# A change to a kernel

A Trainium2 kernel in raw Bass. Each change is traced through the code before it is run; then its result is given, and at the end why.

## The inputs

From the reference program:

~~~python
kernel_name = 'mk_decoder_postln_d2_seqx_r4_39d455'
~~~

The reference program's inputs, by name, type and shape:

~~~text
x: float32 [8, 256, 256]
ctx_768: float32 [8, 77, 192]
L0_attn_W_in: float32 [1024, 256]
L0_attn_conv_w: float32 [512, 4]
L0_attn_conv_b: float32 [512]
L0_attn_W_xproj: float32 [544, 512]
L0_attn_D: float32 [512]
L0_attn_W_out: float32 [256, 512]
L0_xattn_Wq: float32 [256, 1024]
L0_xattn_Wk: float32 [192, 1024]
L0_xattn_Wv: float32 [192, 1024]
L0_xattn_Wo: float32 [1024, 256]
L0_xattn_bo: float32 [256]
L0_ffn_w12: float32 [8, 512, 256]
L0_ffn_w3: float32 [8, 256, 256]
L0_ffn_shared_w1: float32 [1024, 256]
L0_ffn_shared_w2: float32 [1024, 256]
L0_ffn_shared_w3: float32 [256, 1024]
L0_ffn_router_w: float32 [8, 256]
L0_ffn_expert_bias: float32 [8]
L1_attn_w_qkv: float32 [768, 256]
L1_attn_w_out: float32 [256, 256]
L1_attn_b_out: float32 [256]
L1_xattn_Wq: float32 [256, 1024]
L1_xattn_Wk: float32 [192, 1024]
L1_xattn_Wv: float32 [192, 1024]
L1_xattn_Wo: float32 [1024, 256]
L1_xattn_bo: float32 [256]
L1_ffn_g_info: float32 [12, 2, 256]
L1_ffn_W_qkv: float32 [256, 768]
L1_ffn_W_proj: float32 [256, 256]
L1_ffn_b_proj: float32 [256]
~~~

## The kernel

This version passes the check below. Parts that the changes do not touch are left out, as marked.

~~~python
from contextlib import ExitStack
from itertools import chain
import numpy as np
import concourse.bass as bass
from concourse import mybir
F32 = mybir.dt.float32
F32R = mybir.dt.float32r
BF16 = mybir.dt.bfloat16
F16 = mybir.dt.float16
LIFT = float(10 * np.log(2.0))
ALU = mybir.AluOpType
ACT = mybir.ActivationFunctionType
AX = mybir.AxisListType
RMAX = bass.bass_isa.ReduceOp.max
P = 128
B, S, D, CK, CD = 8, 256, 256, 77, 192
# ... lines 17 to 21 left out
A = slice(None)
# ... lines 23 to 35 left out
    at, out = 0, {}
# ... lines 37 to 42 left out
P1, N1 = places(LAY1)
P1F, N1F = places(LAY1F)
PR, NR = places(LAYR)
PC, NC_ = places(LAYC)
# ... lines 47 to 50 left out
    def at(self, *step):
        return self.sem, self.value[step]
    def up(self, *step):
        self.n += 1
        assert self.value[step] == self.n, (step, self.n)
        return self.sem
# ... lines 57 to 62 left out
def pair_of(t, pl, name, c):
    return part(t[0], pl, name, c), part(t[1], pl, name, c)
def cols(t, *idx):
    return tuple(v[idx] for v in t)
def mm3(pe, o, l, r, start, stop):
    pe.matmul(o, l[0], r[0], start=start, stop=False)
    pe.matmul(o, l[0], r[1], start=False, stop=False)
    return pe.matmul(o, l[1], r[0], start=False, stop=stop)
def pause(n):
    for _ in range(n):
        yield
def beside(gens):
    gens = list(gens)
    while gens:
        for g in list(gens):
            try:
                next(g)
                yield
            except StopIteration:
                gens.remove(g)
def together(gens):
    for _ in beside(gens):
        pass
def program(nc, x_in, ctx_in, w0_in, w0f_in, wu_in, wr_in, w1_in, w1f_in, const_in, out, keep):
    es = ExitStack()
    with es:
        def sb(name, n, dt=F32, scope=es):
            return scope.enter_context(nc.sbuf_tensor(name, [P, n], dt))
        def sem(name):
            return es.enter_context(nc.semaphore(name))
# ... lines 93 to 105 left out
        vm, vmi, mhalf, lift = (part(cst, PC, n) for n in ("vm", "vmi", "half", "lift"))
        streams = []
        for i in range(2):
# ... lines 109 to 111 left out
            st.ps = es.enter_context(nc.psum_tensor(f"ps{i}", [P, 2048], F32))
# ... lines 113 to 115 left out
        def work(scope, phase, nf, nr):
            for st in streams:
                st.m[phase] = sb(f"m{phase}{st.i}", nf, F32, scope)
                st.r[phase] = sb(f"r{phase}{st.i}", nr, F32R, scope)
        def bank(st, i, n=512):
            return st.ps[:, 512 * i:512 * i + n]
        def pair(st, i):
            return st.ps[:, 1024 * i:1024 * (i + 1)]
# ... lines 124 to 130 left out
        w1, w1_raw = weights("w1", N1, phw)
        w1f = sb("w1f", N1F, F32, phw)
        ph2 = ExitStack()
        work(ph2, 2, 1024, 2048)
        xTall = tuple(sb(f"xTall{i}", 4096, F32R, ph2)[:, :].rearrange("p (k n) -> p k n", k=2) for i in range(2))
        gates = sb("gates", 128, F32, ph2)
        raw = sb("raw", 2 * UW, F32, ph2)
        uw = [tuple(sb(f"uw{i}{j}", UW, F32R, ph2) for j in range(2)) for i in range(2)]
        wr = sb("wr", NR, F32, ph2)
# ... lines 140 to 146 stand in the diff
        work(ph4, 4, 13168, 8432)
        onesr_t = sb("onesr", P, F32R, ph4)
        onesr = onesr_t[:, :]
        for st in streams:
            st.diag = sb(f"diag{st.i}", 128, F32R, ph4)
        ph4.close()
        d_cst, d_ctx, d_w0f, d_kv, d_wr, d_w1f, d_w1, d_wp, d_out = (
            sem(f"d_{n}") for n in ("cst", "ctx", "w0f", "kv", "wr", "w1f", "w1", "wp", "out"))
# ... lines 155 to 159 left out
        LN = ["add", "bs0", "bs1", "ba", "ln"]
# ... lines 161 to 174 left out
        G4 = range(4)
        XPE = ["v0", "v1", "k0", "k1", "xT", "q0", "q1", "s0", "s1", "s2", "s3", "t0", "t1", "o0", "t2", "o1", "t3", "o2", "o3", "y"]
        XACT = ["v0", "v1", "k0", "k1", "xT", "q0", "q1", "e0", "e1", "e2", "e3", "t0", "t1", "o0", "t2", "o1", "t3", "o2", "o3"]
        XDVE = ["xT", "m0", "u0", "m1", "u1", "n0", "r0", "m2", "u2", "n1", "r1", "m3", "u3", "n2", "r2", "n3", "r3", "o0", "o1", "o2", "o3", *LN]
        def xpool(L, b):
# ... lines 180 to 188 stand in the diff
            return [s for k in range(max(map(len, rows))) for r in rows if k < len(r) for s in r[k]]
        def a_rounds(i):
            pe = [[f"mx{i}{j}{g}"] for j, g in JG] + [[f"tr{i}"]] + [[]] * i
            ac = [[]] * 4 + [[f"Tr{i}"]] + [[]] * i
            dv = [[f"nm{i}{j}{g}"] for j, g in JG] + [[]] + [[]] * i
            for g in G4:
                pe += [[f"s{i}{g}"], [], [f"o{i}{g}"]]
# ... lines 196 to 205 stand in the diff
        M_PE = [[[f"mx{i}{j}{g}"] for j, g in JG] + [[f"tr{i}"]] for i in range(2)]
        M_ACT = [[[]] * 4 + [[f"Tr{i}"]] for i in range(2)]
        M_DVE = [[[f"nm{i}{j}{g}"] for j, g in JG] for i in range(2)]
        W_R = [tuple(r[5 + i:] for r in a_rounds(i)) for i in range(2)]
# ... lines 210 to 248 left out
        for st in streams:
            i, bs = st.i, st.batches
            st.l0_pe = Signal(sem(f"l0_pe{i}"), steps(["xT", "xb", "z", "proj", "bc", "y"], bs))
            st.l0_act = Signal(sem(f"l0_act{i}"), steps(["xT", "xb", "z", "xc", "xr", "B", "abs", "exp", "ln", "y"], bs))
            st.l0_dve = Signal(sem(f"l0_dve{i}"), steps(["z0", "xT", *CONV, "xr", "Bc", "g", "sp", "dl", "yf", "y", *LN], bs))
# ... lines 254 to 260 left out
            st.moe_pe = Signal(sem(f"moe_pe{i}"), [(b, "xT") for b in bs] + moe_pe())
            st.gate_pe = Signal(sem(f"gate_pe{i}"), [(b, "sc") for b in bs])
            st.moe_act = Signal(sem(f"moe_act{i}"), [(b, "xT") for b in bs] + [(*t, s) for t in MOE for s in ("silu", "hi")])
# ... lines 264 to 268 left out
            st.a_pe = Signal(sem(f"a_pe{i}"), steps(A1PE, bs))
            st.a_act = Signal(sem(f"a_act{i}"), steps(A1ACT, bs))
            st.a_dve = Signal(sem(f"a_dve{i}"), steps(A1DVE, bs))
            st.a_pool = Signal(sem(f"a_pool{i}"), steps(["z0", "z", "bias", "ve", "rs"], bs))
            st.q_pe = Signal(sem(f"q_pe{i}"), steps(["xT", "qkv"], bs))
            st.q_act = Signal(sem(f"q_act{i}"), steps(["xT", "c0", "c1", "c2"], bs))
            st.q_dve = Signal(sem(f"q_dve{i}"), steps(["xT", "sq", "qg", "dq", "gq", "sc", "sim"], bs))
            st.q_pool = Signal(sem(f"q_pool{i}"), steps(["bias", "pow"], bs))
            st.f_pe = Signal(sem(f"f_pe{i}"), ffn_steps("pe", bs))
            st.f_act = Signal(sem(f"f_act{i}"), [("bd0",), *ffn_steps("act", bs)])
# ... lines 279 to 285 stand in the diff
        def c4(v):
            return v.rearrange("p (c n) -> p c n", c=4)
        def l0_views(st):
            v = Stream()
# ... lines 290 to 292 left out
            v.xr = tuple(c4(r[:, 1024 * i:1024 * (i + 1)]) for i in (0, 1))
            v.yr = tuple(c4(r[:, 1024 * i:1024 * (i + 1)]) for i in (2, 3))
            v.win, v.wxp, v.wout = pair_of(w0, P0, "win", 2), pair_of(w0, P0, "wxp", 4), pair_of(w0, P0, "wout", 4)
            v.cv = part(w0f, P0F, "conv", 4)
            return v
        def x_views(st, L):
            v = Stream()
            phase = 3 if L else 1
            m, r = st.m[phase], st.r[phase]
            v.V = m[0:CK, 0:1024]
            v.Kf = m[:, 1024:2256]
            v.K = v.Kf.rearrange("p (c n) -> p c n", c=8)
# ... lines 305 to 312 stand in the diff
            v.wq, v.wo, v.bo = pair_of(w, pl, "wq", 2), pair_of(w, pl, "wo", 8), part(wf, plf, "bo")
            wkv = part(wf, plf, "wkv", 3)
# ... lines 315 to 336 stand in the diff
            m, r, n = st.m[4], st.r[4], b // 2 % 2
            v.qp = m[:, 0:2048].rearrange("p (j h n) -> p j h n", j=2, h=16)
            v.kp = m[:, 2048:4096].rearrange("p (j h n) -> p j h n", j=2, h=16)
            v.vas = [m[:, a:a + 816].bitcast(BF16).rearrange("p (k h i n) -> p k h i n", k=2, h=16, i=3) for a in (4096, 4912)]
            v.va = v.vas[n]
            v.qx = m[0:32, 5728:6752].rearrange("p (h n) -> p h n", h=16)
            v.rawf = m[:, 6752:8288]
            v.raw = k2(v.rawf)
            px = ctxT[:, 512 * st.i:512 * st.i + 512]
            v.pxf, v.pxh, v.pxl = px[:, 0:256], px[:, 256:384].bitcast(F16), px[:, 384:512].bitcast(F16)
# ... lines 347 to 360 left out
        def half_of(st, v, i):
            h = Stream()
            h.i, h.va, h.o = i, v.va[:, :, 8 * i:8 * i + 8, :, :], v.o[:, :, 128 * i:128 * i + 128]
            h.qp, h.kp = (w[:, :, 8 * i:8 * i + 8, :] for w in (v.qp, v.kp))
            h.qT, h.kT = (w[:, 4 * i:4 * i + 4, :] for w in (v.qT, v.kT))
            h.pf, h.ph, h.pl = v.p[i]
            h.s3 = st.sm[:, 64 + 80 * i:132 + 80 * i].rearrange("p (j a n) -> p j a n", j=2, a=2)
            h.rc = st.sm[:, 224 + 4 * i:228 + 4 * i].rearrange("p (j a) -> p j a", j=2)
            return h
# ... lines 370 to 374 left out
        wao, wfq, wfp = pair_of(w1, P1, "wqkv", 2), pair_of(w1, P1, "fqkv", 2), pair_of(wp, {"p": (0, 512)}, "p", 2)
        def ln_room(st, room=None):
# ... lines 377 to 453 left out
        def _(pe):
            def tp(o, i, n=128):
                return pe.transpose(o, i, ident[0:n, 0:n])
# ... lines 457 to 462 left out
            def l0(st, b):
# ... lines 464 to 469 left out
                xT = xT_of(st, 1)
# ... lines 471 to 504 left out
            def xattn(st, b, L):
                v, sig, act_, dve_ = x_views(st, L), st.x_pe[L], st.x_act[L], st.x_dve[L]
                mix_dve = st.a_dve if L else st.l0_dve
                xT = xT_of(st, 3 if L else 1)
# ... lines 509 to 561 left out
                def weigh_values(g):
                    for hh in range(4):
                        h = 4 * g + hh
                        r = 64 * (hh % 2)
                        m = pe.matmul(bank(st, 2 + g % 2)[r:r + 64, 256 * (hh // 2):256 * (hh // 2) + 256], v.V[:, 64 * h:64 * h + 64], v.PT[g % 2][:, 256 * hh:256 * hh + 256], start=True, stop=True)
                    m.then_inc(sig.up(b, f"o{g}"), 1)
# ... lines 568 to 664 left out
            def qkv(st, b, w, sig, dve_):
                xT = xT_of(st, 3)
# ... lines 667 to 674 left out
            def turn(st, hv, s, step):
                i = hv.i
                for c in range(4):
                    for j in range(2):
                        m = tp(pair(st, i)[:, c * 256 + j * 128:c * 256 + (j + 1) * 128], s[:, j, 2 * c:2 * c + 2, :].rearrange("p h n -> p (h n)"))
                m.then_inc(step, 1)
            def maxima(st, b, hv, K, sig, act_, dve_, ready, also=()):
                i, qT, kT = hv.i, hv.qT, hv.kT
# ... lines 683 to 699 left out
            def weigh(st, b, hv, K, sig, act_, dve_, vok, front=None, guard=None):
                i, qT, kT = hv.i, hv.qT, hv.kT
# ... lines 702 to 704 left out
                for g in G4:
                    if g:
                        pe.wait_ge(*dve_.at(b, f"s3{i}{g - 1}"))
                        if g == 1 and front is not None:
                            pe.wait_ge(*act_.at(front, f"Tk{i}"))
                        if g == 2 and front is not None:
                            pe.wait_ge(*act_.at(front, f"Tq{i}"))
# ... lines 712 to 723 left out
                    if front is not None and g < 2:
                        pe.wait_ge(*act_.at(front, f"{('Tk', 'Tq')[g]}{i}"))
# ... lines 726 to 737 left out
            def project(st, b, v, w, sig, dve_):
                for c in range(2):
                    for j in range(2):
                        m = tp(bank(st, 0)[:, c * 256 + j * 128:c * 256 + (j + 1) * 128], v.o[:, j, c * 128:(c + 1) * 128])
                m.then_inc(sig.up(b, "oT"), 1)
                yield
                pe.wait_ge(*dve_.at(b, "oT"))
                for j in range(2):
                    for c in range(2):
# ... lines 747 to 752 stand in the diff
                if b >= 2:
# ... lines 754 to 780 stand in the diff
                turn_x(st, b, st.q_pe)
                qkv(st, b, wfq, st.q_pe, st.q_dve)
                yield
                yield
            def second(st):
                for b in st.batches:
# ... lines 787 to 793 stand in the diff
                v, sig, act_, dve_ = f_views(st, b), st.f_pe, st.f_act, st.f_dve
                hs = [half_of(st, v, i) for i in range(2)]
                yield
                pe.wait_ge(*dve_.at(b, "xq"))
                for i in range(2):
# ... lines 799 to 802 left out
                    turn(st, hs[i], hs[i].kp, sig.up(b, f"tk{i}"))
                    yield
                for i in range(2):
                    if b >= 2:
                        pe.wait_ge(*act_.at(b - 2, f"e{i}1"))
                    else:
                        pe.wait_ge(*act_.at(b, f"Tk{i}"))
# ... lines 810 to 851 left out
            def fa(st, b):
# ... lines 853 to 858 left out
                hs = [half_of(st, v, i) for i in range(2)]
# ... lines 860 to 876 left out
        def _(act):
            def copy(o, i):
                return act.activation(o, i, ACT.Copy)
# ... lines 880 to 1002 left out
            def weights1():
# ... lines 1004 to 1011 left out
                copy(wp[0][:, :], wp_raw[:, :]).then_inc(w1s["hi"].up("wp"), 1)
                yield
            def gating(st):
                for n, b in enumerate(st.batches):
# ... lines 1016 to 1018 left out
                    act.activation(st.sm[:, 32:48], bank(st, 1)[:, 0:16], ACT.Tanh, scale=0.5).then_inc(st.gate_act.up(b, "th"), 1)
# ... lines 1020 to 1023 left out
            def stack(q, qp, kp, sig, b):
                for j in range(2):
                    qh = qp[:, j, :, 0:32].rearrange("p h (a n) -> p h a n", a=2).bitcast(F32R)
                    copy(qh, q[:, j, 0:16, :].unsqueeze(2).to_broadcast([P, 16, 2, 16]))
                    kh = kp[:, j, :, 0:64].rearrange("p h (a n) -> p h a n", a=2)[:, :, :, 0:16].bitcast(F32R)
                    copy(kh, q[:, j, 16:32, :].unsqueeze(2).to_broadcast([P, 16, 2, 16])).then_inc(sig.up(b, f"st{j}"), 1)
            def turned(st, b, i, d, sig, pe_, step):
                act.wait_ge(*pe_.at(b, "t" + step[1:]))
                copy(d.rearrange("p c n -> p (c n)"), pair(st, i)).then_inc(sig.up(b, step), 1)
            def maxima(st, b, hv, sig, pe_):
                yield from pause(4)
                turned(st, b, hv.i, hv.qT, sig, pe_, f"Tr{hv.i}")
                yield
            def weigh(st, b, hv, scale, sig, pe_, dve_, before=None):
                i = hv.i
                yield from pause(i)
                for g in G4:
                    act.wait_ge(*pe_.at(b, f"s{i}{g}"))
                    if g:
                        act.wait_ge(*pe_.at(b, f"o{i}{g - 1}"))
                    elif before is not None:
                        act.wait_ge(*pe_.at(before, f"o{i}3"))
                    act.activation(hv.ph.rearrange("p (a n) -> p a n", a=2), pair(st, i).rearrange("p (a n) -> p a n", a=2), ACT.Exp, scale=scale, bias=lift)
                    act.activation(hv.pf, pair(st, i).rearrange("p (a n) -> p a n", a=2), ACT.Exp, scale=scale, bias=lift).then_inc(sig.up(b, f"e{i}{g}"), 1)
                    yield from pause(3)
            def project(st, b, v, sig, pe_):
                act.wait_ge(*pe_.at(b, "oT"))
# ... lines 1051 to 1056 stand in the diff
                    act.wait_ge(*st.q_dve.at(b - 2, "sim"))
                    act.wait_ge(d_kp[st.i], 16 * (b // 2))
# ... lines 1059 to 1080 stand in the diff
                act.wait_ge(*st.x_dve[1].at(b, "ln"))
                turned_x(st, b, xT_of(st, 3)[0], pe_, sig)
                qkv = k2(st.m[3][:, 1024:2560])
                act.wait_ge(*pe_.at(b, "qkv"))
                for j in range(2):
                    copy(qkv[:, j, 0:512], bank(st, 2 + j)).then_inc(sig.up(b, f"c{j}"), 1)
                copy(qkv[:, :, 512:768], k2(bank(st, 1))).then_inc(sig.up(b, "c2"), 1)
                yield
                yield
            def second(st):
                for b in st.batches:
# ... lines 1092 to 1098 stand in the diff
                act.activation(bdf[:, 0:128], ident, ACT.Copy, scale=0.0)
                act.activation(bdf[:, 128:240], ident[:, 0:112], ACT.Copy, scale=0.0).then_inc(st.f_act.up("bd0"), 1)
            copy(onesr, ones).then_inc(onesr_ok.up("onesr"), 1)
            def front(st, b):
                v, sig, pe_, dve_ = f_views(st, b), st.f_act, st.f_pe, st.f_dve
                hs = [half_of(st, v, i) for i in range(2)]
# ... lines 1105 to 1116 left out
                act.wait_ge(*dve_.at(b, "tl"))
                copy(v.va[:, :, :, 0, 0:16], vraw).then_inc(sig.up(b, "vh"), 1)
                act.wait_ge(*dve_.at(b, "vr"))
                copy(v.va[:, :, :, 1, 0:16], vraw).then_inc(sig.up(b, "vm"), 1)
# ... lines 1121 to 1123 left out
            def register_maxima(st, b, v):
# ... lines 1125 to 1129 left out
                src = bank(st, 0)[:, 0:256].rearrange("p (c n) -> p c n", c=8)
                copy(v.bd[0:64, :, 0:8], src[0:64, :, 0:8])
                copy(v.bd[64:128, :, 8:16], src[64:128, :, 0:8]).then_inc(sig.up(b, "bd"), 1)
                yield from pause(4)
            def registers(st, b, v):
# ... lines 1135 to 1139 left out
                act.activation(v.pxf, bank(st, 0)[:, 0:256], ACT.Exp, scale=0.25, bias=lift).then_inc(sig.up(b, "re"), 1)
                yield
                yield
            def fa(st, b):
# ... lines 1144 to 1147 left out
                hs = [half_of(st, v, i) for i in range(2)]
# ... lines 1149 to 1161 left out
        def _(dve):
            def tt(o, a, b_, op):
                return dve.tensor_tensor(o, a, b_, op)
# ... lines 1165 to 1170 left out
            def reduce(o, i, op, **kw):
                return dve.tensor_reduce(o, i, AX.X, op, **kw)
# ... lines 1173 to 1175 left out
            def layernorm(st, b, sig, pool_, ps=None, room=None):
                xb = xb_of(b)
                s6, mv, rs = ln_room(st, room)
                if ps is not None:
                    tt(xb, ps, xb, ALU.add).then_inc(sig.up(b, "add"), 1)
                    dve.wait_ge(*sig.at(b, "add"))
                for j in range(2):
                    dve.bn_stats(s6[:, j, :], xb[:, j, :]).then_inc(sig.up(b, f"bs{j}"), 1)
                for j in range(2):
                    dve.wait_ge(*sig.at(b, f"bs{j}"))
                    g = dve.bn_aggr(mv[:, j, :], s6[:, j, :])
                g.then_inc(sig.up(b, "ba"), 1)
                yield
                dve.wait_ge(*pool_.at(b, "rs"))
                for j in range(2):
                    n = ts(xb[:, j, :], xb[:, j, :], mv[:, j, 0:1], rs[:, j:j + 1], ALU.subtract, ALU.mult)
                n.then_inc(sig.up(b, "ln"), 1)
# ... lines 1193 to 1238 left out
            def xattn(st, b, L):
# ... lines 1240 to 1244 left out
                def shift(u):
                    dve.wait_ge(*pe_.at(b, f"s{u}"))
                    src = pair(st, u % 2).rearrange("p (a n) -> p a n", a=2)[:, :, 0:308].rearrange("p a (h n) -> p a h n", h=4)
                    mx = v.mx[u].rearrange("p (a h) -> p a h", a=2)
# ... lines 1249 to 1322 left out
            def gating(st):
                sm, sig = st.sm, st.moe_dve
# ... lines 1325 to 1360 left out
            tt(gsq, gvec, gvec, ALU.mult).then_inc(gsum.up("sq"), 1)
            dve.wait_ge(*gsum.at("sq"))
            reduce(gg, gsq.rearrange("p (h n) -> p h n", h=16), ALU.add).then_inc(gsum.up("gg"), 1)
            def stack(q, qp, kp, sig, act_, b):
                for j in range(2):
                    dve.wait_ge(*act_.at(b, f"st{j}"))
                    tt(qp[:, j, :, 32:48].bitcast(F32R), q[:, j, 0:16, :], qp[:, j, :, 0:16], ALU.subtract)
                    t = tt(kp[:, j, :, 16:32].bitcast(F32R), q[:, j, 16:32, :], kp[:, j, :, 0:16], ALU.subtract)
                t.then_inc(sig.up(b, "tl"), 1)
            def maxima(st, b, hv, sig, pe_, turned_at):
                i = hv.i
                dve.wait_ge(*turned_at)
                for j, g in JG:
                    dve.wait_ge(*pe_.at(b, f"mx{i}{j}{g}"))
                    reduce(hv.qp[:, j, 4 * g:4 * g + 4, 48].rearrange("p (c a) -> p a c", a=2),
                           pair(st, i).rearrange("p (a c n) -> p a c n", a=2, c=2), ALU.max, negate=True).then_inc(sig.up(b, f"nm{i}{j}{g}"), 1)
                    yield
                yield
            def weigh(st, b, hv, sig, pe_, act_):
# ... lines 1380 to 1382 left out
                for g in G4:
                    yield
                    dve.wait_ge(*act_.at(b, f"e{i}{g}"))
                    tt(pl, hv.pf, ph, ALU.subtract).then_inc(sig.up(b, f"pl{i}{g}"), 1)
# ... lines 1387 to 1389 left out
                    reduce(hv.s3.rearrange("p j a n -> p (j a) n"), ob, ALU.add).then_inc(sig.up(b, f"s3{i}{g}"), 1)
                    dve.wait_ge(*sig.at(b, f"s3{i}{g}"))
                    dve.reciprocal(hv.rc, hv.s3[:, :, :, 16]).then_inc(sig.up(b, f"rc{i}{g}"), 1)
                    dve.wait_ge(*sig.at(b, f"rc{i}{g}"))
                    tt(hv.o[:, :, 32 * g:32 * g + 32].rearrange("p j (a n) -> p j a n", a=2), hv.s3[:, :, :, 0:16],
                       hv.rc.unsqueeze(3).to_broadcast([P, 2, 2, 16]), ALU.mult).then_inc(sig.up(b, f"on{i}{g}"), 1)
                    yield
            def project(st, b, v, sig, pe_, act_, pool_, bias):
                dve.wait_ge(*act_.at(b, "oT"))
                tt(v.oT[1], k2(bank(st, 0)), v.oT[0].bitcast(F32), ALU.subtract).then_inc(sig.up(b, "oT"), 1)
                yield
# ... lines 1401 to 1434 stand in the diff
                qq, dq = k2(st.sm[:, 32:64]), k2(st.sm[:, 64:96])
                turned_x(st, b, xT_of(st, 3), act_, sig)
                yield
                dve.wait_ge(*act_.at(b, "c1"))
                qv = qkv[:, :, 0:256]
                tt(sq, qv, qv, ALU.mult).then_inc(sig.up(b, "sq"), 1)
                tt(qg, qv, gvec.unsqueeze(1).to_broadcast([P, 2, 256]), ALU.mult).then_inc(sig.up(b, "qg"), 1)
                dve.wait_ge(*sig.at(b, "qg"))
                reduce(qq, sq.rearrange("p j (h n) -> p j h n", h=16), ALU.add)
                reduce(dq, qg.rearrange("p j (h n) -> p j h n", h=16), ALU.add).then_inc(sig.up(b, "dq"), 1)
                dve.wait_ge(*sig.at(b, "dq"))
                dve.wait_ge(*gsum.at("gg"))
                tt(qq, qq, gg.unsqueeze(1).to_broadcast([P, 2, 16]), ALU.mult).then_inc(sig.up(b, "gq"), 1)
                dve.wait_ge(*st.q_pool.at(b, "pow"))
                tt(dq, dq, qq, ALU.mult).then_inc(sig.up(b, "sc"), 1)
                dve.wait_ge(*sig.at(b, "sc"))
                reduce(sim[:, 2 * b:2 * b + 2], dq, ALU.add).then_inc(sig.up(b, "sim"), 1)
                yield
            def second(st):
                for b in st.batches:
                    yield from a1(st, b)
                    yield from xattn(st, b, 1)
                    yield from fq(st, b)
            together([*[second(st) for st in streams], *[chain(*[norm_only(st, b) for b in st.batches[1:]]) for st in streams]])
            last_q(dve)
            ts(sim, sim, 1.0 / 16.0, None, ALU.mult).then_inc(pick.up(0), 1)
            dve.wait_ge(*pick.at(0))
            tt(tmp16, sim, vm, ALU.mult).then_inc(pick.up(1), 1)
            dve.wait_ge(*pick.at(1))
            stt(tmpb, vmi, -BIG, tmp16, ALU.mult, ALU.add)
            stt(tmp16, vmi, BIG, tmp16, ALU.mult, ALU.add).then_inc(pick.up(2), 1)
            dve.wait_ge(*pick.at(2))
            reduce(ext[:, 0:1], tmpb, ALU.max)
            reduce(ext[:, 1:2], tmp16, ALU.min, negate=True).then_inc(pick.up(3), 1)
            dve.wait_ge(*pick_all.at("max"))
            tt(den, ext2[:, 0:1], ext2[:, 1:2], ALU.add)
            ts(tmp16, sim, ext2[:, 1:2], None, ALU.add).then_inc(pick.up(4), 1)
            dve.wait_ge(*pick.at(4))
            ts(den, den, 0.9, None, ALU.mult).then_inc(pick.up(5), 1)
# ... lines 1474 to 1546 left out
            def fa(st, b):
# ... lines 1548 to 1553 left out
                hs = [half_of(st, v, i) for i in range(2)]
# ... lines 1555 to 1573 left out
        def _(pool):
# ... lines 1575 to 1583 left out
            def layernorm(st, b, dve_, sig, room=None):
                s6, mv, rs = ln_room(st, room)
                pool.wait_ge(*dve_.at(b, "ba"))
                pool.tensor_scalar(rs, mv[:, :, 1], EPS, None, ALU.add).then_inc(sig.up(b, "ve"), 1)
                pool.wait_ge(*sig.at(b, "ve"))
                pool.tensor_tensor(rs, rs, mhalf[:, 0:2], ALU.pow).then_inc(sig.up(b, "rs"), 1)
                yield
# ... lines 1591 to 1630 left out
            def split_unit(n):
                i = n % 2
                pool.wait_ge(*unit["hi"].at(n))
                pool.tensor_tensor(uw[i][1][:, :], raw[:, UW * i:UW * (i + 1)], uw[i][0][:, :].bitcast(F32), ALU.subtract).then_inc(unit["lo"].up(n), 1)
            split_unit(0)
            split_unit(1)
            def moe(st):
                hf = st.m[2][:, 0:1024]
                for turn, (n, k) in enumerate(MOE):
# ... lines 1640 to 1642 left out
                    pool.tensor_tensor(st.r[2][:, 1024:2048], hf, st.r[2][:, 0:1024].bitcast(F32), ALU.subtract).then_inc(st.moe_pool.up(n, k, "lo"), 1)
                    yield
                yield
            def weights1():
                yield
                yield
                for a in range(0, N1, 960):
                    pool.wait_ge(*w1s["hi"].at(a))
                    pool.tensor_tensor(w1[1][:, a:a + 960], w1_raw[:, a:a + 960], w1[0][:, a:a + 960].bitcast(F32), ALU.subtract).then_inc(w1s["lo"].up(a), 1)
# ... lines 1652 to 1654 left out
                pool.tensor_tensor(wp[1][:, :], wp_raw[:, :], wp[0][:, :].bitcast(F32), ALU.subtract).then_inc(w1s["lo"].up("wp"), 1)
                yield
            together([*[moe(st) for st in streams], weights1()])
            def norm_only(st, b):
                yield from layernorm(st, b, st.n_dve, st.n_pool, n_room(st))
                yield
            together([norm_only(st, st.batches[0]) for st in streams])
            last_moe(pool)
            pool.wait_ge(d_w1f, 16)
            def a1(st, b):
                v, sig = a_views(st), st.a_pool
# ... lines 1666 to 1679 stand in the diff
                sig = st.q_pool
                qq = k2(st.sm[:, 32:64])
                pool.wait_ge(*st.x_dve[1].at(b, "ln"))
                add_bias(st, b, part(w1f, P1F, "fb"), st.q_pe, sig)
                yield
                pool.wait_ge(*st.q_dve.at(b, "gq"))
                pool.tensor_tensor(qq, qq, k2(mhalf), ALU.pow).then_inc(sig.up(b, "pow"), 1)
                yield
            def second(st):
                for b in st.batches:
                    yield from a1(st, b)
                    yield from xattn(st, b, 1)
                    yield from fq(st, b)
            together([*[second(st) for st in streams], *[chain(*[norm_only(st, b) for b in st.batches[1:]]) for st in streams]])
            last_q(pool)
            for st in streams:
                v, sig = f_views(st, st.i), st.f_pool
                pool.memset(v.qp[:, :, :, 48:64], 0.0)
                pool.memset(v.kp[:, :, :, 48:64], 0.0).then_inc(sig.up("z"), 1)
# ... lines 1699 to 1702 left out
                pool.memset(v.kp[:, :, :, 48:49], 1.0).then_inc(sig.up("clean"), 1)
# ... lines 1704 to 1729 left out
def kernel(**inputs):
# ... lines 1731 to 1746 left out
    s1 = a["L0_ffn_shared_w1"].T.reshape(2, P, 4, 256)
    s2 = a["L0_ffn_shared_w2"].T.reshape(2, P, 4, 256)
    s12 = np.concatenate([s1, s2], 3).transpose(2, 0, 1, 3)
    s3 = a["L0_ffn_shared_w3"].T.reshape(4, 2, P, 256)
    up = np.concatenate([w12, s12], 0).transpose(2, 0, 1, 3).reshape(P, NU, 1024)
# ... lines 1752 to 1754 left out
    w1 = np.concatenate([rows(a["L1_attn_w_qkv"].T), rows(a["L1_attn_w_out"].T), rows(a["L1_xattn_Wq"]), rows(a["L1_xattn_Wo"]),
# ... lines 1756 to 1767 left out
    args = [nc.dram_tensor(k, v.shape, F32, kind="ExternalInput").ap() for k, v in arrays.items()]
    args.append(nc.dram_tensor("out_dram", (B * S, D), F32, kind="ExternalOutput").ap())
    args.append(nc.dram_tensor("keep_dram", (B, P, 1536), F32, kind="Internal").ap())
# ... lines 1771 to 1773 left out
~~~

## The check

Each version is built for the chip and then run in the instruction-level simulator with its race detector on. The run must end, and the outputs must be finite and agree with the reference within bounds. A version can fail by a data race, a semaphore race, a deadlock, NaN or inf, wrong values, a read of memory that it has not written, or a refusal by the build. The simulator fills memory that was never written with NaN and refuses most reads of bytes that still belong to an earlier tile. The race detector takes semaphore waits and drains, with what follows from them, as order. Queue order serves between TensorE's matmuls and transposes, except in the row-tile case below; on another engine it does not order a compute instruction's write after an earlier compute instruction's read, whatever the distance. It also counts as data races, when nothing orders them, two engines on one PSUM bank and 32-partition quadrant, reads included; two matmuls from different row tiles of one tiling mode into one bank and quadrant; and two Pool instructions in which different Q7 cores both read or both write the same 16 partitions, the cores being counted from each operand's start partition. A wait on an engine's compute instruction covers its earlier compute instructions. Most reads of SBUF or PSUM bytes last written under another tensor's name are refused, padding included.

## Change 1, to the kernel above

~~~diff
--- before.py
+++ after.py
@@ -140,7 +140,7 @@
         rwr = tuple(sb(f"rwr{j}", 16, F32R, ph2) for j in range(2))
         ph2.close()
         ph3 = ExitStack()
-        work(ph3, 3, 6960, 5120)
+        work(ph3, 3, 8192, 4096)
         ph3.close()
         phw.close()
         ph4 = ExitStack()
@@ -180,9 +180,11 @@
             return [*(["kz"] if L or b < 2 else []), "bias", "p0", "p1", "p2", "p3", "ve", "rs"]
         def steps(names, batches, *head):
             return [(*head, b, s) for b in batches for s in names]
-        A1PE = ["xT", "qkv", "tq1", "tq0", "tk1", "tk0"]
-        A1ACT = ["xT", "st0", "st1", "vh", "vm", "Tq1", "Tq0", "Tk1", "Tk0"]
-        A1DVE = ["xT", "c", "a0", "t0", "a1", "t1", "tl", "vr", "vl"]
+        MX, EXP = [f"mx{c}" for c in G4], [f"e{u}" for u in range(8)]
+        SPE = ["s0", "s1", "s2", "o0", "s3", "s4", "o1", "s5", "s6", "o2", "s7", "o3"]
+        A1PE = ["xT", "qkv", "tk", "tq", *MX, "t2", *SPE, "t3", "oT", "y"]
+        A1ACT = ["xT", "va", "Tk", "Tq", "T2", *EXP, "oT"]
+        A1DVE = ["xT", "c", "a0", "t0", "a1", "t1", *[f"nm{c}" for c in G4], *[f"ot{c}" for c in G4], "rc", "on", "oT", *LN]
         JG = [(j, g) for j in range(2) for g in range(2)]
         def turns(parts, lags):
             rows = [[[]] * lag + p for p, lag in zip(parts, lags)]
@@ -196,10 +198,6 @@
                 ac += [[f"e{i}{g}"], [], []]
                 dv += [[], [f"pl{i}{g}"], [f"s3{i}{g}", f"rc{i}{g}", f"on{i}{g}"]]
             return pe, ac, dv
-        AR = [a_rounds(i) for i in range(2)]
-        A1PE = A1PE + turns([r[0] for r in AR], (0, 0)) + ["oT", "y"]
-        A1ACT = A1ACT + turns([r[1] for r in AR], (0, 0)) + ["oT"]
-        A1DVE = A1DVE + turns([r[2] for r in AR], (0, 0)) + ["oT", *LN]
         F_PE = [[], ["tk0"], ["tk1"], ["tq0"], ["tq1"]]
         F_ACT = [["st0", "st1"], ["Tk0"], ["Tk1"], ["vh", "vm", "Tq0"], ["Tq1"]]
         F_DVE = [["z", "tl", "f", "qx", "xq"], [], [], ["vr", "vl"], []]
@@ -279,7 +277,7 @@
             st.f_dve = Signal(sem(f"f_dve{i}"), ffn_steps("dve", bs))
             st.f_pool = Signal(sem(f"f_pool{i}"), [("z",), ("clean",), *steps(["ve", "rs"], bs)])
         def xT_of(st, phase):
-            a = 3072 if phase == 1 else 0
+            a = 0 if phase == 4 else 3072
             return tuple(st.r[phase][:, a + 512 * i:a + 512 * (i + 1)].rearrange("p (k n) -> p k n", k=2) for i in range(2))
         def k2(v):
             return v.rearrange("p (k n) -> p k n", k=2)
@@ -305,8 +303,7 @@
             v.QT = m[:, 2256:4304].rearrange("p (c n) -> p c n", c=8)
             v.PT = [m[0:CK, 2256 + 1024 * i:3280 + 1024 * i] for i in range(2)]
             v.Pf = [m[:, 4304 + 616 * u:4920 + 616 * u] for u in range(4)]
-            a = 1024 if L else 0
-            v.OT = tuple(r[:, a + 2048 * i:a + 2048 + 2048 * i].rearrange("p (c n) -> p c n", c=8) for i in range(2))
+            v.OT = tuple(r[:, 2048 * i:2048 + 2048 * i].rearrange("p (c n) -> p c n", c=8) for i in range(2))
             v.mx, v.rc = ([st.sm[:, a + 8 * u:a + 8 * u + 8] for u in range(4)] for a in (32, 64))
             v.at = (0, 2, 3, 1) if L else (0, 1, 2, 3)
             w, pl, wf, plf = (w1, P1, w1f, P1F) if L else (w0, P0, w0f, P0F)
@@ -315,22 +312,21 @@
             v.kw = [(wkv[:, 0, :], 0), (wkv[:, 2, :], B * CP)]
             v.vw = [(wkv[:, 1, :], 0), (wkv[:, 2, :], 2 * B * CP)]
             return v
+        def attn_views(v, st, m, r, p, o):
+            v.QK = m[:, 0:2048].rearrange("p (j h n) -> p j h n", j=2, h=32)
+            v.qT, v.kT = (m[:, a:a + 1024].rearrange("p (c n) -> p c n", c=4) for a in (2048, 3072))
+            v.P = [m[:, a:a + 1024] for a in (p, p + 1024, p + 2048)]
+            v.OT = m[:, o:o + 1024].rearrange("p (c n) -> p c n", c=4)
+            v.o = k2(m[:, o + 1024:o + 1536])
+            v.oT = tuple(k2(r[:, 512 * i:512 * (i + 1)]) for i in range(2))
+            v.rc = st.sm[:, 64:96].rearrange("p (j h) -> p j h", j=2)
         def a_views(st):
             v = Stream()
             m, r = st.m[3], st.r[3]
-            v.qp = m[:, 0:2048].rearrange("p (j h n) -> p j h n", j=2, h=16)
-            v.kp = m[:, 2048:4096].rearrange("p (j h n) -> p j h n", j=2, h=16)
-            v.va = m[:, 4096:4912].bitcast(BF16).rearrange("p (k h i n) -> p k h i n", k=2, h=16, i=3)
-            v.qT, v.kT = (r[:, a:a + 2048].rearrange("p (c n) -> p c n", c=8) for a in (1024, 3072))
-            v.oT = tuple(k2(r[:, 1024 + 512 * i:1536 + 512 * i]) for i in range(2))
-            v.o = k2(m[:, 4912:5424])
-            v.t1 = m[:, 4912:5936].rearrange("p (j h n) -> p j h n", j=2, h=32)
-            v.t2 = m[:, 5936:6448].rearrange("p (h n) -> p h n", h=32)
-            v.vf = m[:, 6448:6960].rearrange("p (k h n) -> p k h n", k=2, h=16)
-            v.p = []
-            for i in range(2):
-                q, k = (w[:, :, 8 * i:8 * i + 8, :].rearrange("p j h n -> p j (h n)") for w in (v.qp, v.kp))
-                v.p.append((k, q[:, 0, :].bitcast(F16), q[:, 1, :].bitcast(F16)))
+            attn_views(v, st, m, r, 5120, 0)
+            v.va = m[:, 4096:5120].rearrange("p (k h n) -> p k h n", k=2, h=16)
+            v.t1 = m[:, 5120:6144].rearrange("p (j h n) -> p j h n", j=2, h=32)
+            v.t2 = m[:, 6144:6656].rearrange("p (h n) -> p h n", h=32)
             return v
         def f_views(st, b):
             v = Stream()
@@ -747,6 +743,60 @@
                         m = mm3(pe, bank(st, 1)[:, j * 256:(j + 1) * 256], cols(v.oT, A, c, slice(j * 128, (j + 1) * 128)), cols(w, A, c), c == 0, c == 1)
                 m.then_inc(sig.up(b, "y"), 1)
                 yield
+            def turn_heads(st, o, v, h0, step):
+                for c in range(4):
+                    for j in range(2):
+                        m = tp(o[:, c * 256 + j * 128:c * 256 + (j + 1) * 128], v.QK[:, j, h0 + 4 * c:h0 + 4 * c + 4, :].rearrange("p h n -> p (h n)"))
+                m.then_inc(step, 1)
+            def maxima_of(st, b, v, sig, dve_):
+                for c in range(4):
+                    if c:
+                        pe.wait_ge(*dve_.at(b, f"nm{c - 1}"))
+                    for j in range(2):
+                        for a in range(4):
+                            r = 32 * a
+                            m = pe.matmul(bank(st, a)[:, 256 * j:256 * j + 256], v.qT[r:r + 32, c, 128 * j:128 * j + 128], v.kT[r:r + 32, c, :], start=True, stop=True)
+                    m.then_inc(sig.up(b, f"mx{c}"), 1)
+                    yield
+                pe.wait_ge(*dve_.at(b, "nm3"))
+            def attend(st, b, v, sig, act_, dve_, first):
+                def weigh_values(c):
+                    pe.wait_ge(*act_.at(b, f"e{2 * c + 1}"))
+                    if c > 1:
+                        pe.wait_ge(*dve_.at(b, f"ot{c - 2}"))
+                    for k in range(2):
+                        for a in range(4):
+                            w = v.P[(2 * c + a // 2) % 3].rearrange("p (a k n) -> p a k n", a=2, k=2)
+                            m = pe.matmul(bank(st, 2 + c % 2)[32 * a:32 * a + 32, 0:256], v.va[:, k, 4 * c + a, :], w[:, a % 2, k, :], start=k == 0, stop=k == 1)
+                    m.then_inc(sig.up(b, f"o{c}"), 1)
+                for u in range(8):
+                    pe.wait_ge(*(act_.at(b, f"e{u - 1}") if u else first))
+                    for k in range(2):
+                        for a in range(2):
+                            r = 64 * (u % 2) + 32 * a
+                            m = pe.matmul(bank(st, a)[:, 256 * k:256 * k + 256], v.kT[r:r + 32, u // 2, 128 * k:128 * k + 128], v.qT[r:r + 32, u // 2, :], start=True, stop=True)
+                    m.then_inc(sig.up(b, f"s{u}"), 1)
+                    if u and u % 2 == 0:
+                        weigh_values(u // 2 - 1)
+                    yield
+                weigh_values(3)
+            def turn_out(st, b, v, sig):
+                for c in range(4):
+                    for j in range(2):
+                        m = tp(bank(st, j)[:, 128 * c:128 * c + 128], v.OT[:, c, 128 * j:128 * j + 128])
+                m.then_inc(sig.up(b, "t3"), 1)
+            def project_out(st, b, v, w, sig, dve_):
+                for c in range(2):
+                    for j in range(2):
+                        m = tp(bank(st, 2)[:, c * 256 + j * 128:c * 256 + (j + 1) * 128], v.o[:, j, c * 128:(c + 1) * 128])
+                m.then_inc(sig.up(b, "oT"), 1)
+                yield
+                pe.wait_ge(*dve_.at(b, "oT"))
+                for j in range(2):
+                    for c in range(2):
+                        m = mm3(pe, bank(st, 1)[:, j * 256:(j + 1) * 256], cols(v.oT, A, c, slice(j * 128, (j + 1) * 128)), cols(w, A, c), c == 0, c == 1)
+                m.then_inc(sig.up(b, "y"), 1)
+                yield
             def a1(st, b):
                 v, sig, act_, dve_ = a_views(st), st.a_pe, st.a_act, st.a_dve
                 pe.wait_ge(*st.n_dve.at(b, "ln"))
@@ -754,27 +804,27 @@
                     pe.wait_ge(*st.q_dve.at(b - 2, "sim"))
                     pe.wait_ge(*st.q_act.at(b - 2, "c2"))
                 turn_x(st, b, sig)
+                yield
                 qkv(st, b, wao, sig, dve_)
-                yield from pause(3)
-                pe.wait_ge(*dve_.at(b, "tl"))
+                yield
+                yield
+                pe.wait_ge(*dve_.at(b, "t1"))
                 pe.wait_ge(*st.a_pool.at(b, "z"))
-                hs = [half_of(st, v, i) for i in range(2)]
-                turn(st, hs[1], hs[1].qp, sig.up(b, "tq1"))
-                yield
-                pe.wait_ge(*dve_.at(b, "vr"))
-                turn(st, hs[0], hs[0].qp, sig.up(b, "tq0"))
-                yield
-                pe.wait_ge(*act_.at(b, "Tq1"))
-                turn(st, hs[1], hs[1].kp, sig.up(b, "tk1"))
-                yield
-                pe.wait_ge(*act_.at(b, "Tq0"))
-                turn(st, hs[0], hs[0].kp, sig.up(b, "tk0"))
-                yield
-                yield from beside([chain(maxima(st, b, hv, 49, sig, act_, dve_, act_.at(b, f"Tk{hv.i}")),
-                                         weigh(st, b, hv, 49, sig, act_, dve_, dve_.at(b, "vl"))) for hv in hs])
-                for i in range(2):
-                    pe.wait_ge(*dve_.at(b, f"on{i}3"))
-                yield from project(st, b, v, pair_of(w1, P1, "wao", 2), sig, dve_)
+                pe.wait_ge(*act_.at(b, "va"))
+                turn_heads(st, pair(st, 0), v, 16, sig.up(b, "tk"))
+                turn_heads(st, pair(st, 1), v, 0, sig.up(b, "tq"))
+                yield
+                pe.wait_ge(*act_.at(b, "Tq"))
+                yield from maxima_of(st, b, v, sig, dve_)
+                turn_heads(st, pair(st, 1), v, 0, sig.up(b, "t2"))
+                yield
+                yield from attend(st, b, v, sig, act_, dve_, act_.at(b, "T2"))
+                yield
+                pe.wait_ge(*dve_.at(b, "ot3"))
+                turn_out(st, b, v, sig)
+                yield
+                pe.wait_ge(*dve_.at(b, "on"))
+                yield from project_out(st, b, v, pair_of(w1, P1, "wao", 2), sig, dve_)
                 yield
             def fq(st, b):
                 pe.wait_ge(*st.x_dve[1].at(b, "ln"))
@@ -787,7 +837,7 @@
                     yield from a1(st, b)
                     yield from xattn(st, b, 1)
                     yield from fq(st, b)
-            together([*[second(st) for st in streams], *[pause(6) for st in streams]])
+            together([second(st) for st in streams])
             last_q(pe)
             pe.wait_ge(*onesr_ok.at("onesr"))
             def front(st, b):
@@ -1051,6 +1101,19 @@
                 copy(v.oT[0], k2(bank(st, 0))).then_inc(sig.up(b, "oT"), 1)
                 yield
                 yield
+            def attend(st, b, v, sig, pe_):
+                for u in range(8):
+                    act.wait_ge(*pe_.at(b, f"s{u}"))
+                    if u > 2:
+                        act.wait_ge(*pe_.at(b, f"o{(u - 3) // 2}"))
+                    act.activation(v.P[u % 3], pair(st, 0), ACT.Exp, scale=0.25).then_inc(sig.up(b, f"e{u}"), 1)
+                    yield
+            def turned_heads(st, b, o, i, sig, pe_, step):
+                act.wait_ge(*pe_.at(b, "t" + step[1:]))
+                copy(o.rearrange("p c n -> p (c n)"), pair(st, i)).then_inc(sig.up(b, step), 1)
+            def project_out(st, b, v, sig, pe_):
+                act.wait_ge(*pe_.at(b, "oT"))
+                copy(v.oT[0], k2(bank(st, 2))).then_inc(sig.up(b, "oT"), 1)
             def a1(st, b):
                 v, sig, pe_, dve_ = a_views(st), st.a_act, st.a_pe, st.a_dve
                 if b >= 2:
@@ -1059,22 +1122,22 @@
                 turned_x(st, b, xT_of(st, 3)[0], pe_, sig)
                 yield
                 yield
-                act.wait_ge(*dve_.at(b, "t1"))
-                stack(v.t1, v.qp, v.kp, sig, b)
-                yield
+                act.wait_ge(*pe_.at(b, "qkv"))
                 act.wait_ge(*st.a_pool.at(b, "z"))
-                copy(v.va[:, :, :, 0, 0:16], bank(st, 1).rearrange("p (k h n) -> p k h n", k=2, h=16)).then_inc(sig.up(b, "vh"), 1)
-                act.wait_ge(*dve_.at(b, "vr"))
-                copy(v.va[:, :, :, 1, 0:16], v.vf).then_inc(sig.up(b, "vm"), 1)
-                hs = [half_of(st, v, i) for i in range(2)]
-                for i in (1, 0):
-                    turned(st, b, i, hs[i].qT, sig, pe_, f"Tq{i}")
-                    yield
-                for i in (1, 0):
-                    turned(st, b, i, hs[i].kT, sig, pe_, f"Tk{i}")
-                    yield
-                yield from beside([chain(maxima(st, b, hv, sig, pe_), weigh(st, b, hv, 0.25, sig, pe_, dve_)) for hv in hs])
-                yield from project(st, b, v, sig, pe_)
+                copy(v.va[:, :, :, 0:16], bank(st, 1).rearrange("p (k h n) -> p k h n", k=2, h=16)).then_inc(sig.up(b, "va"), 1)
+                yield
+                turned_heads(st, b, v.kT, 0, sig, pe_, "Tk")
+                turned_heads(st, b, v.qT, 1, sig, pe_, "Tq")
+                yield
+                yield from pause(4)
+                turned_heads(st, b, v.qT, 1, sig, pe_, "T2")
+                yield
+                yield from attend(st, b, v, sig, pe_)
+                yield
+                yield
+                project_out(st, b, v, sig, pe_)
+                yield
+                yield
                 yield
             def fq(st, b):
                 sig, pe_ = st.q_act, st.q_pe
@@ -1092,7 +1155,7 @@
                     yield from a1(st, b)
                     yield from xattn(st, b, 1)
                     yield from fq(st, b)
-            together([*[second(st) for st in streams], *[pause(6) for st in streams]])
+            together([second(st) for st in streams])
             last_q(act)
             for st in streams:
                 bdf = st.r[4][:, 0:240]
@@ -1401,34 +1464,59 @@
                 dve.wait_ge(*pe_.at(b, "y"))
                 dve.wait_ge(*bias)
                 yield from layernorm(st, b, sig, pool_, k2(bank(st, 1)))
+            def maxima_of(st, b, v, sig, pe_):
+                for c in range(4):
+                    dve.wait_ge(*pe_.at(b, f"mx{c}"))
+                    reduce(v.QK[:, :, 4 * c:4 * c + 4, 16].rearrange("p j a -> p a j"), st.ps[:, :].rearrange("p (a j n) -> p a j n", a=4, j=2),
+                           ALU.max, negate=True).then_inc(sig.up(b, f"nm{c}"), 1)
+                    yield
+            def out_of(st, b, v, sig, pe_, c):
+                dve.wait_ge(*pe_.at(b, f"o{c}"))
+                dve.tensor_copy(v.OT[:, c, :], bank(st, 2 + c % 2)[:, 0:256]).then_inc(sig.up(b, f"ot{c}"), 1)
+            def divide(st, b, v, sig, pe_):
+                dve.wait_ge(*pe_.at(b, "t3"))
+                src = pair(st, 0).rearrange("p (j h n) -> p j h n", j=2, h=16)
+                dve.reciprocal(v.rc, src[:, :, :, 16]).then_inc(sig.up(b, "rc"), 1)
+                dve.wait_ge(*sig.at(b, "rc"))
+                tt(v.o.rearrange("p j (h n) -> p j h n", h=16), src[:, :, :, 0:16], v.rc.unsqueeze(3).to_broadcast([P, 2, 16, 16]), ALU.mult).then_inc(sig.up(b, "on"), 1)
+            def project_out(st, b, v, sig, pe_, act_, pool_, bias):
+                dve.wait_ge(*act_.at(b, "oT"))
+                tt(v.oT[1], k2(bank(st, 2)), v.oT[0].bitcast(F32), ALU.subtract).then_inc(sig.up(b, "oT"), 1)
+                yield
+                dve.wait_ge(*pe_.at(b, "y"))
+                dve.wait_ge(*bias)
+                yield from layernorm(st, b, sig, pool_, k2(bank(st, 1)))
+                yield
             def a1(st, b):
                 v, sig, pe_, act_ = a_views(st), st.a_dve, st.a_pe, st.a_act
                 if b >= 2:
                     dve.wait_ge(d_kp[st.i], 16 * (b // 2))
                 turned_x(st, b, xT_of(st, 3), act_, sig)
                 yield
+                yield
                 dve.wait_ge(*pe_.at(b, "qkv"))
+                dve.wait_ge(*st.a_pool.at(b, "z"))
                 qk = pair(st, 1).rearrange("p (j h n) -> p j h n", j=2, h=32)
                 tt(v.t1, qk, ropec.unsqueeze(2).to_broadcast([P, 2, 32, 16]), ALU.mult).then_inc(sig.up(b, "c"), 1)
                 for j in range(2):
                     tt(v.t2[:, :, 0:8], qk[:, j, :, 8:16], ropes[:, j, 0:8].unsqueeze(1).to_broadcast([P, 32, 8]), ALU.mult)
                     tt(v.t2[:, :, 8:16], qk[:, j, :, 0:8], ropes[:, j, 8:16].unsqueeze(1).to_broadcast([P, 32, 8]), ALU.mult).then_inc(sig.up(b, f"a{j}"), 1)
                     dve.wait_ge(*sig.at(b, f"a{j}"))
-                    tt(v.t1[:, j, :, :], v.t1[:, j, :, :], v.t2, ALU.add).then_inc(sig.up(b, f"t{j}"), 1)
+                    tt(v.QK[:, j, :, 0:16], v.t1[:, j, :, :], v.t2, ALU.add).then_inc(sig.up(b, f"t{j}"), 1)
                     dve.wait_ge(*sig.at(b, f"t{j}"))
                 yield
-                stack(v.t1, v.qp, v.kp, sig, act_, b)
-                yield
-                dve.wait_ge(*act_.at(b, "vh"))
-                vp = bank(st, 1).rearrange("p (k h n) -> p k h n", k=2, h=16)
-                tt(v.vf, vp, v.va[:, :, :, 0, 0:16], ALU.subtract).then_inc(sig.up(b, "vr"), 1)
-                dve.wait_ge(*act_.at(b, "vm"))
-                tt(v.va[:, :, :, 2, 0:16], v.vf, v.va[:, :, :, 1, 0:16], ALU.subtract).then_inc(sig.up(b, "vl"), 1)
-                yield from pause(4)
-                hs = [half_of(st, v, i) for i in range(2)]
-                yield from beside([chain(maxima(st, b, hv, sig, pe_, pe_.at(b, f"tk{hv.i}")), weigh(st, b, hv, sig, pe_, act_)) for hv in hs])
-                yield from project(st, b, v, sig, pe_, act_, st.a_pool, st.a_pool.at(b, "bias"))
-                yield
+                yield
+                yield from maxima_of(st, b, v, sig, pe_)
+                yield
+                for u in range(8):
+                    if u and u % 2 == 0:
+                        out_of(st, b, v, sig, pe_, u // 2 - 1)
+                    yield
+                out_of(st, b, v, sig, pe_, 3)
+                yield
+                divide(st, b, v, sig, pe_)
+                yield
+                yield from project_out(st, b, v, sig, pe_, act_, st.a_pool, st.a_pool.at(b, "bias"))
             def fq(st, b):
                 sig, pe_, act_, m = st.q_dve, st.q_pe, st.q_act, st.m[3]
                 qkv, sq, qg = k2(m[:, 1024:2560]), k2(m[:, 0:512]), k2(m[:, 512:1024])
@@ -1666,14 +1754,13 @@
                 if b >= 2:
                     pool.wait_ge(*st.q_dve.at(b - 2, "sim"))
                     pool.wait_ge(d_kp[st.i], 16 * (b // 2))
-                pool.memset(v.qp[:, :, :, 48:64], 0.0)
-                pool.memset(v.kp[:, :, :, 48:64], 0.0)
-                pool.memset(v.va[:, :, :, 1:3, 16:17], 0.0)
-                pool.memset(v.va[:, :, :, 0:1, 16:17], 1.0).then_inc(sig.up(b, "z0"), 1)
+                pool.memset(v.QK[:, :, :, 16:32], 0.0)
+                pool.memset(v.va[:, :, :, 17:32], 0.0)
+                pool.memset(v.va[:, :, :, 16:17], 1.0).then_inc(sig.up(b, "z0"), 1)
                 pool.wait_ge(*sig.at(b, "z0"))
-                pool.memset(v.kp[:, :, :, 48:49], 1.0).then_inc(sig.up(b, "z"), 1)
+                pool.memset(v.QK[:, :, 16:32, 16:17], 1.0).then_inc(sig.up(b, "z"), 1)
                 add_bias(st, b, part(w1f, P1F, "bao"), st.a_pe, sig)
-                yield from pause(7 + 35 + 1)
+                yield from pause(20)
                 yield from layernorm(st, b, st.a_dve, sig)
                 yield
             def fq(st, b):
~~~

### Trace

1. The hunks in order.
- `work(ph3, 3, 8192, 4096)`: m3 grows from 6960 to 8192 words, r3 shrinks from 5120 to 4096.
- Step lists A1PE, A1ACT and A1DVE are rewritten; AR is removed.
- `xT_of`: phase 3 moves to r 3072; phase 4 stays at 0.
- `x_views`: OT starts at r 0 for both layers.
- `attn_views`/`a_views`: new m3 and r3 layout.
- PE: `turn_heads`, `maxima_of`, `attend`, `turn_out`, `project_out`, a new `a1`; pauses are dropped.
- ACT, DVE and Pool get matching a1 bodies.

2. Space. Each stream goes from 12080 to 12288 words, so two streams add 1664 bytes per partition. The scratch and weight sizes stand in omitted lines, so no total can be formed. Phase 4's `work` tensors alone take 2*(13168+8432)*4 = 172800 bytes without phw, and growth in phase 3 is small.

3. Layout of m3. QK 0:2048, qT 2048:3072, kT 3072:4096, va 4096:5120, P at 5120, 6144, 7168 and ending at 8192. t1 5120:6144 and t2 6144:6656 lie under P0 and P1. OT 0:1024 and o 1024:1536 lie under QK. r3: oT 0:1024, xT 3072:4096. Nothing leaves a tensor. xattn's Pf ends at 4304+616*4 = 6768.

4. Do the signal lists match the issue order? PE: xT, qkv, tk, tq, mx0..mx3, t2; then u=0 gives s0, u=1 s1, u=2 s2 and o0, u=3 s3, u=4 s4 and o1, u=5 s5, u=6 s6 and o2, u=7 s7, then o3; then t3, oT, y. This is SPE with its ends. ACT: xT, va, Tk, Tq, T2, e0..e7, oT. DVE: xT, c, a0, t0, a1, t1, nm0..3, ot0..3, rc, on, oT, LN. All equal the lists, so the assertion in `up` holds.

5. Is every byte of QK written before the transposes? Pool clears `QK[:, :, :, 16:32]` and sets K's column 16 to 1 after waiting on z0. DVE writes 0:16 in the two `ADD` lines. PE waits on t1, z and va. The reads of t1 follow a wait on a0, which covers c; t2 is rewritten for j=1 only after the t0 wait. va: ACT writes 0:16, Pool writes 16 and 17:32. No unwritten word remains.

6. Transposes. `turn_heads` writes c*256+j*128, and the views have c=4, n=256. Head 4c+a lies on partitions 32a. tk goes to banks 0 and 1: bank 1 was read by ACT's va, which is awaited, and bank 0 by the xT steps, covered by the same waits. tq goes to banks 2 and 3, whose DVE readers end at t1. Tk and Tq wait on their own steps.

7. Maxima. At c=0, row tile a=0..3 writes bank a, j=0 and 1 at columns 0 and 256. The row tiles never share a bank here. c=1 waits for nm0 and c=3 for nm2; nm3 is awaited at the end. The DVE view `(a j n)` gives [P,4,2,256], reduced to a,j, and the output view is also a,j. Column 16 of q is zero during this, so the maximum is the raw one. DVE waited on z before overwriting Pool's zeros. t2 then turns q with -max, and K's 1 in column 16 adds it to each score.

8. Row tiles in `attend`: u=0 uses rows 0 and 32 into banks 0 and 1; u=1 uses rows 64 and 96 into the same banks. Is that a race between row tiles? `pe.wait_ge(... e{u-1})` stands between, and e0 waited for s0, so the earlier writes are complete. u=0 against maxima c=3: row 0 in bank 0, row 32 in bank 1, the same tiles, with nm3 awaited too. Starts 0/32/64/96 are those the Trainium skill's "TensorE: Matmul & The Clock Gate" allows.

9. The P ring. u=3 rewrites P0, waits o0 (unit 0 read). u=4 rewrites P1, waits o0. u=5 rewrites P2 (unit 2), waits o1. u=6 rewrites P0 (unit 3), waits o1. u=7 rewrites P1 (unit 4), waits o2. All correct. The first P0 write overlays t1, but e0 follows s0, which follows PE's wait on DVE t1.

10. `weigh_values(c)` reads units 2c and 2c+1 after e(2c+1). It writes quadrants 32a of bank 2+c%2, with start at k=0. The four groups open in one bank lie in different quadrants, which the Trainium skill's "PSUM — Partial Sum Buffer" calls independent. Bank 2 was read by T2, which is awaited before s0. c=2 waits ot0 and c=3 waits ot1. ACT reads banks 0 and 1 while PE rewrites them? No: s(u) waits e(u-1).

11. OT overlays QK's j=0 half, and its first write waits o0, later on PE than t2. All 128 rows come from four written quadrants. turn_out writes banks 0 and 1 after ot3; ACT's e7 was awaited by the last weigh. Head 4c+a lands at column 32h of bank j, which fits `(j h n)`. Column 16 is the sum, at least about 1. `on` writes o after rc; PE waits on it before transposing into bank 2, last read by ot2. y goes to bank 1, whose reader `on` is done. Each DVE operation has at most one PSUM tensor input.

12. Moved xT against OT[1] at r 2048:4096 in xattn. The printed step lists put q0 and q1 before s and o, and OT comes after o, so the last xT read precedes. The later fq xT write waits for `ln`, which follows y, the reader of OT. The exact xattn writes are in omitted lines.

13. Cross-stream order, counted in rounds. PE: xT 0, qkv 1, tk/tq 3, mx 4-7, t2 8, s0 9, s7 16, o3 17, t3 18, oT 19, y 20, xattn 22. ACT: xT 0, va 2, Tk/Tq 3, T2 8, e0 9 to e7 16, oT 19, xattn 22. DVE: t1 2, nm 4-7, ot0 11, ot1 13, ot2 15, ot3 17, divide 18, oT 19, ba 20. Pool: memsets 0, ve/rs 20, then 22. Each wait names the same or an earlier round, acyclic inside it: PE round 15 needs ot0 from 11, ACT round 16 needs o2 from 15. Dropping `pause(6)` alters nothing, for those generators emit nothing. No cycle.

14. Reuse by the next batch. Pool waits on sim and d_kp before memsets over the kept qkv at 1024:2560; ACT and DVE wait on d_kp. rc at sm 64:96 overlays dq, read by sim, which PE awaited before this batch. For the first batches the guard is `last_moe`, whose body is omitted, as are possible other uses of AR or of `xT_of` with phase 2.

15. fp32 scores and weights replace split products; the shift makes exponents at most about zero. No loss is visible.

16. Weighing. No fault was found. The riskiest new access is u=1's score matmuls from rows 64 and 96 into banks that u=0 wrote from rows 0 and 32, closed by `pe.wait_ge(*(act_.at(b, f"e{u - 1}") if u else first))`. What risk remains lies in omitted lines. The forecast is that the version passes.

Verdict before the run: it passes the check (chance of passing: 82 in 100).

### Result

The version passed the check. It also gave the right result on a Trainium2 chip.

## Why change 1 passed

A near version failed with a data race:

~~~text
PsumBankConflict: PSUM bank conflict (core 0): PE WRITE(ps0) and the earlier Activation READ(ps0) both use PSUM bank 1, partitions 0-31, and nothing orders them: the earlier instruction is Activation instruction #390 and engine PE is only synchronized with Activation instructions through #389.
Prior Instruction I-13546 : ACT Activation wait:S[a_pool0]>=2 out=[dt.float32@m30_set+4096:[[8192, 128], [32, 32], [1, 16]]] in=[dt.float32@ps0_set+512:[[2048, 128], [1, 512]], 0, 1, 0] func=ActivationFunctionType.Copy  update:S[a_act0]++1
[cut]
~~~

From that version to this one:

~~~diff
--- before.py
+++ after.py
@@ -811,4 +811,5 @@
                 pe.wait_ge(*dve_.at(b, "t1"))
                 pe.wait_ge(*st.a_pool.at(b, "z"))
+                pe.wait_ge(*act_.at(b, "va"))
                 turn_heads(st, pair(st, 0), v, 16, sig.up(b, "tk"))
                 turn_heads(st, pair(st, 1), v, 0, sig.up(b, "tq"))
~~~

The place where order could most easily have broken is PSUM bank 1 after the projection. ACT's "va" copy reads `bank(st, 1)`, and the PE then turns the K heads into `pair(st, 0)`, banks 0 and 1.

In the kernel before the change the copy "vh" read bank 1. DVE's "vr" waited on "vh", and the PE waited on "vr" before `turn(st, hs[0], hs[0].qp, ...)` wrote that pair. The change removes this chain.

The waits on DVE "t1" and Pool "z" do not replace it. ACT itself waits for "z" before copying, so "z" comes before the read, and DVE no longer waits on ACT's copy of V. `pe.wait_ge(*act_.at(b, "va"))` supplies the order.

The near version differs by that line alone. Its message names PE WRITE(ps0) against ACT's read at ps0+512, bank 1. The prior instruction waits for `S[a_pool0]>=2` ("z"), writes m30+4096 (`v.va`) and updates a_act0, so it is the "va" copy. The PE was synchronized only through Activation instruction #389, and the copy is #390.

The rule is that two engines on one bank and quadrant need an order. The check and the message state it, and the Trainium skill's "PSUM — Partial Sum Buffer" agrees for the chip. This version's chip run gave the right result; for the near version no chip run is shown.

The trace in hindsight. The forecast was right. Step 6 decided it: "bank 1 was read by ACT's va, which is awaited" is the very order whose removal fails. It gives that one clause and does not ask whether "t1" and "z" would suffice without it. Step 16 ranks the score matmuls as riskiest; the near run does not test them.

The recounts hold: 1664 and 172800 bytes, the P ring's o0, o0, o1, o1, o2, and the rounds in step 13. 

Steps 2, 12 and 14 rested partly on left-out lines: the space total, the writes inside xattn, and `last_moe` with other uses of AR and `xT_of`. The pass settles these doubts for this build and the simulator.

To carry over. When a change drops an intermediate step that read a PSUM bank, find the chain of waits that ran through it, and check that the bank's next writer still waits on every remaining reader, since a reader's own prerequisite, here "z", does not cover the read.
